# A change to a kernel

A Trainium2 kernel in raw Bass. Each change is traced through the code before it is run; then its result is given, and at the end why.

## The inputs

From the reference program:

~~~python
kernel_name = 'mk_perceiver_d2_seqx_r8_e2c65c'
~~~

The reference program's inputs, by name, type and shape:

~~~text
x: float32 [4, 128, 128]
ctx_1024: float32 [4, 2048, 128]
L0_xattn_Wq: float32 [128, 128]
L0_xattn_bq: float32 [128]
L0_xattn_Wk: float32 [128, 128]
L0_xattn_bk: float32 [128]
L0_xattn_Wv: float32 [128, 128]
L0_xattn_bv: float32 [128]
L0_xattn_Wo: float32 [128, 128]
L0_xattn_bo: float32 [128]
L0_attn_W_in: float32 [128, 512]
L0_attn_conv_w: float32 [256, 1, 4]
L0_attn_conv_b: float32 [256]
L0_attn_W_x: float32 [256, 40]
L0_attn_W_dt: float32 [8, 256]
L0_attn_b_dt: float32 [256]
L0_attn_A_log: float32 [256, 16]
L0_attn_D: float32 [256]
L0_attn_W_out: float32 [256, 128]
L0_ffn_w_gate: float32 [512, 128]
L0_ffn_w_up: float32 [512, 128]
L0_ffn_w_down: float32 [128, 512]
L1_xattn_Wg: float32 [128, 128]
L1_xattn_bg: float32 [128]
L1_xattn_Wo: float32 [128, 128]
L1_xattn_bo: float32 [128]
L1_attn_w_qkv: float32 [384, 128]
L1_attn_w_proj: float32 [128, 128]
L1_attn_b_proj: float32 [128]
L1_attn_rel_bias_table: float32 [32, 16]
L1_ffn_W1: float32 [512, 128]
L1_ffn_b1: float32 [512]
L1_ffn_W2: float32 [128, 512]
L1_ffn_b2: float32 [128]
~~~

## The kernel

This version passes the check below. Parts that the changes do not touch are left out, as marked.

~~~python
from contextlib import ExitStack
import concourse.bass as bass
from concourse import mybir
ALU = mybir.AluOpType
ACT = mybir.ActivationFunctionType
F32 = mybir.dt.float32
BF16 = mybir.dt.bfloat16
AX = mybir.AxisListType.X
P = 128
NB = 4
D = 128
T = NB * P
NH, HD = 16, 8
HG = 4
NG = NH // HG
KEYS = 2048
NC = KEYS // P
DH = 2
NS = 16
DTR = 8
CONV = 4
INNER = 512
IC = INNER // P
NDA = 4
# ... lines 25 to 33 left out
EARLY = [("x", T), ("ident", P), ("wqT", D), ("wkT", D), ("wvT", D)]
COLS = [("bq", 1), ("bk", 1), ("bv", 1), ("head_mask", HG), ("conv_b", DH), ("b_dt", DH), ("d_skip", DH),
        ("a_log", DH * NS), ("b1", IC), ("bg", 1), ("one_hot", BC), ("woT", D), ("head_rows", D)]
LATE = [("w_in", 4 * P), ("w_x", DH * DBC), ("w_dt", DH * P), ("w_out", DH * D), ("w_gateT", INNER),
        ("w_upT", INNER), ("w_downT", INNER), ("w1T", INNER), ("w2T", INNER), ("wgT", D), ("wo1", D),
        ("wqkvT", 3 * D), ("w_projT", D), ("bias_table", NH), ("bias_hot", 2 * P)]
ROWS = ["bo0", "bo1", "b_proj", "b2"]
LAG = 2
INVERSE, INVERSE_T, VALUES, SCALE, PROJECT, ADD, RSTD, NORM, TURN = 6, 7, 8, 9, 10, 11, 11, 12, 13
def due(t, stage):
    b = (t - stage) // NG
    return b if (t - stage) % NG == 0 and 0 <= b < NB else None
STEPS = NG * (NB - 1) + TURN + 1, 4 * NB
# ... lines 47 to 56 stand in the diff
        out[name] = (at, at + width)
        at += width
    return out, at
def two_layers(nc, early, cols, late, rows, ctx_T, taps, ctx, out):
    st = ExitStack()
    with st:
        def sb(name, shape, dt=F32):
            return st.enter_context(nc.sbuf_tensor(name, shape, dt))
        def sem(name):
# ... lines 66 to 75 left out
        def C(name, i=0, n=1):
            return cols_sb[:, co[name][0] + i:co[name][0] + i + n]
        def L(name):
            return late_sb[:, la[name][0]:la[name][1]]
        def row(name):
            return rows_sb[:, ROWS.index(name), :]
        ident = E("ident")
# ... lines 83 to 113 left out
        def turn(branch, shape, dt=F32, at=None):
# ... lines 115 to 118 left out
            at = used.get(branch, 0) if at is None else at
            used[branch] = at + words
            assert used[branch] <= REGION, (branch, used[branch])
            flat = region[:, at:at + words]
# ... lines 123 to 129 left out
        wz = turn("heads", [2, HG, NG, HG, HD], at=used["ssm"])
# ... lines 131 to 137 left out
        w_tap = turn("ssm", [CONV, DH * P])
        xn_pad = turn("ssm", [NB, CONV - 1 + P])
        used["ssm"] = loop_at + 4 * T
        sp = turn("ssm", [DH, 3, T])
        bc_rest = turn("ssm", [T])
        dt_low = turn("ssm", [T])
        state = turn("ssm", [3, T], at=loop_at)
        c_sb = turn("ssm", [2, T])
        read = turn("ssm", [3, T])
        skip = turn("skip", [DH, P], at=loop_at + 12 * T)
        y2 = turn("ssm", [DH, T])
# ... lines 149 to 158 stand in the diff
        wq = [sb(f"wq_{n}", [P, INNER], BF16) for n in w_names]
        w_pair = sb("w_pair", [2, 1])
        w_diag = sb("w_diag", [2, 2])
        q_abs = sb("q_abs", [P, NB])
        q_step = sb("q_step", [P, NB])
        q_inv = sb("q_inv", [P, NB])
        q_mul = sb("q_mul", [P, NB])
        q_gate = sb("q_gate", [P, NB])
        q_up = sb("q_up", [P, NB])
# ... lines 168 to 206 left out
        bank = [st.enter_context(nc.psum_tensor(f"bank{i}", [P, 512], F32)) for i in range(8)]
# ... lines 208 to 215 left out
        def sums_bank(v):
            return bank[2 if v == 2 * NB - 1 else 7]
        def turned_xn(n, b):
            at = bank[[7 - b % 2 * 4, 6 if b else 7, 5 + b % 2, 7 if b == 3 else b][n]]
            return at[:, 3 * P:4 * P] if n == 1 else at[:, b * P:b * P + P]
        def turned_xq(b):
            return bank[0 if b % 2 else 7][:, 0:P // 2].bitcast(BF16)
        def kv_bank(v, i):
# ... lines 224 to 230 stand in the diff
            bc_hi bc_parts dt_sb dt_ps sp_abs sp_exp dt_base delta delta_rest du du_rest read_last skip a_neg pads k_pads b_ps c_ps c_sb
            decay drive drive_pe b_tok_ps b_tok duT duT_sb du_B state read y y2 out_ps q_mul q_rnd h_mul h_rnd xq q_gate xqT xqT_sb gate_ps up_ps silu
            hid hq hqT hqT_sb down g_ps g_sb g_scores c_gate_ps c_gate row_max shift p2 p2T p2T_sb mix mix_sb
            fin ext ext_ps ext_row rng z_inv z_out xnT_all xq8 hid_ps hid_sb h_round h_clip h_q h_q_last down8""".split()
        S = {n: sem("s_" + n) for n in names}
        ctx_T_in = [sem(f"s_ctx_T_in{b}") for b in range(NB)]
        ctx_T_rest_in = sem("s_ctx_T_rest_in")
        ctx_in = [sem(f"s_ctx_in{b}") for b in range(NB)]
        def done(ins, name):
            return ins.then_inc(S[name], 1)
        block = st.enter_context(nc.Block())
        @block.sync
        def _(sp_):
            sp_.dma_start(early_sb[:, :], early).then_inc(S["early_in"], 16)
            for half, here in ((slice(0, NC // 2), ctx_T_in[0]), (slice(NC // 2, NC), ctx_T_rest_in)):
                sp_.dma_start(ctx_T_sb[:, 0, half, :], ctx_T[0][:, half, :]).then_inc(here, 16)
            sp_.dma_start(cols_sb[:, :], cols).then_inc(S["cols_in"], 16)
            for b in range(1, NB):
                sp_.dma_start(ctx_T_sb[:, b, :, :], ctx_T[b]).then_inc(ctx_T_in[b], 16)
            sp_.dma_start(rows_sb[:, :, :].rearrange("p r d -> p (r d)"),
# ... lines 251 to 256 stand in the diff
            sp_.wait_ge(S["state"], 2)
            skewed = bass.AP(bias_dram, 0, [[P * (REL + 2), NH], [REL + 2, P], [1, REL]])
            sp_.dma_start(skewed, bias_vec[:, None, 0:REL].to_broadcast([NH, P, REL])).then_inc(S["bias_out"], 16)
            sp_.wait_ge(S["bias_out"], 16)
            sp_.wait_ge(S["x_ready"], 3 * NB)
            by_query = bass.AP(bias_dram, P - 1, [[REL + 1, P], [P * (REL + 2), NH], [1, P]])
            sp_.dma_start(rel_bias[:, :, :], by_query).then_inc(S["bias_in"], 16)
            for b in (0, 2):
                sp_.wait_ge(S["x_ready"], 5 * NB + b + 1)
                sp_.dma_start(out[b], X[6][:, b, :]).then_inc(S["stored"], 16)
            sp_.wait_ge(S["stored"], 16 * NB)
        @block.gpsimd
        def _(pool):
# ... lines 270 to 274 left out
            done(pool.memset(ones[:, :], 1.0), "ones_set")
            link(pool.memset(wz[:, :, :, :, :, :].rearrange("p i j g k d -> p (i j g k d)"), 0.0))
            done(pool.memset(v_heads[:, :, :, :, :, :].rearrange("p b j g k d -> p (b j g k d)"), 0.0), "pads")
            done(pool.memset(xn_pad[:, :, 0:CONV - 1], 0.0), "pads")
            done(pool.memset(decay[:, :, 0:T:P], 0.0), "pads")
            pool.wait_ge(S["early_in"], 16)
            for i, name in enumerate(("wkT", "wvT")):
# ... lines 282 to 284 left out
            def add_bias(i, name):
                pool.wait_ge(S["rows_in"], 16)
                if i:
                    pool.wait_ge(S["x_ready"], NB * i)
                else:
                    pool.wait_ge(S["early_in"], 16)
                done(pool.tensor_tensor(xb[:, :, :], X[i], row(name)[:, None, :].to_broadcast([P, NB, D]), ALU.add),
                     "xb_ready")
            add_bias(0, "bo0")
            pool.wait_ge(S["late_in"], 16)
            pool.wait_ge(S["taps_in"], 16)
            for j in range(CONV):
                done(pool.tensor_tensor(w_tap[:, j, :], L("w_in")[:, 0:DH * P], w_tap[:, j, :], ALU.mult), "w_tap")
            pool.wait_ge(S["w_scaled"], 1)
            def quantise_weight(i):
# ... lines 300 to 302 left out
                link(pool.tensor_scalar(w_tmp[:, :], L(w_names[i]), w_inv[:, i:i + 1], ROUND, ALU.mult, ALU.add))
                link(pool.tensor_scalar(w_tmp[:, :], w_tmp[:, :], ROUND + top_q, ROUND - top_q, ALU.min, ALU.max))
                done(pool.tensor_scalar(wq[i][:, :], w_tmp[:, :], -ROUND, 1.0, ALU.add, ALU.mult), "w_quant")
# ... lines 306 to 309 left out
            done(pool.tensor_tensor(delta[:, 1, :], du[:, 1, :], sp[:, 1, 1, :], ALU.add), "delta_rest")
            pool.wait_ge(S["delta_rest"], 1)
            pool.wait_ge(S["u"], DH * len(SSM_GROUPS))
            done(pool.tensor_tensor(du[:, 1, :], delta[:, 1, :], u[:, 1, :], ALU.mult), "du_rest")
            for k in range(NS * DH - 1):
# ... lines 315 to 319 left out
                done(pool.tensor_tensor(read[:, k % 3, :], state[:, k % 3, :], c_sb[:, n % 2, :], ALU.mult), "read")
# ... lines 321 to 326 left out
        def _(act):
            steps = [0]
            def link(ins):
                done(ins, "act_step")
                steps[0] += 1
                act.wait_ge(S["act_step"], steps[0])
            def rsqrt_var(i, b):
                act.wait_ge(S["ln_mv"], NB * i + b + 1)
                link(act.activation(lnv[:, b:b + 1], mv[:, b, 1:2], ACT.Ln, bias=eps_col[:, :]))
                done(act.activation(rstd[:, b:b + 1], lnv[:, b:b + 1], ACT.Exp, scale=-0.5), "ln_rstd")
            def copy_xn_T(n, b):
                act.wait_ge(S["xnT"], NB * n + b + 1)
                dst = xn_pad[:, b, CONV - 1:] if n == 1 else xn_T[:, b * P:b * P + P]
                if n == 1:
                    act.wait_ge(S["pads"], 2)
                done(act.activation(dst, turned_xn(n, b), ACT.Copy), "xnT_sb")
            def keys(v):
                act.wait_ge(S["kv_ps"], 2 * v + 2 if v else 1)
                act.wait_ge(S["k_pads"], 1)
                for g in range(NG):
                    rows = slice(32 * g, 32 * g + 32)
                    ins = act.activation(k_groups[rows, g, v * P:v * P + P], bank[6][rows, 0:P], ACT.Identity,
                                         bias=C("bk")[rows, :])
                    if v == 0 and g < NG - 1:
                        done(ins, "k_first")
                done(ins, "k_sb")
            def values(v):
                act.wait_ge(S["kv_ps"], 2 * v + 2)
                done(act.activation(v_T[:, :], kv_bank(v, 1)[:, P:2 * P], ACT.Identity, bias=C("bv")), "vT_sb")
# ... lines 356 to 364 stand in the diff
            def gates(i):
                b0, b1, _, (gate_bank, at) = SSM_GROUPS[i]
                n = (b1 - b0) * P
                act.wait_ge(S["gates_ps"], i + 1)
                done(act.activation(gate[:, :, b0 * P:b1 * P],
                                    bank[gate_bank][:, at:at + DH * n].rearrange("p (h t) -> p h t", h=DH),
                                    ACT.Silu), "gate_sb")
            def heads_out(v):
                act.wait_ge(S["pv"], v + 1)
                if v >= 1:
                    act.wait_ge(S["attn"], v)
                done(act.activation(o_T[:, :], bank[5][:, 0:P], ACT.Copy), "o_sb")
            def self_keys(b):
                act.wait_ge(S["kv_ps"], 2 * NB + 1 + b // (NB - 1))
                for g in range(NG):
                    rows = slice(32 * g, 32 * g + 32)
                    ins = act.activation(k_groups[rows, g, b * P:b * P + P], bank[6][rows, b * P:b * P + P], ACT.Copy)
                done(ins, "k_sb")
            def attention(ph):
                for t in range(STEPS[ph]):
                    if ph == 0 and t % NG == 3 and t // NG + 1 < NB:
                        keys(t // NG + 1)
                    if t < 4 * NB:
# ... lines 388 to 394 left out
                        src = bank[t % 3][:, :].rearrange("p (h k) -> p h k", h=HG) if ph == 0 else neg_biased[:, t % 3]
                        for j in range(HG):
                            h = HG * g + j
                            ins = act.activation(probs[:, w % 4, j, :], src[:, j, :], ACT.Exp,
                                                 bias=neg_max[:, w % 4, j:j + 1], scale=1.0 if ph == 0 else -1.0,
# ... lines 400 to 418 left out
            act.wait_ge(S["early_in"], 16)
            act.wait_ge(S["eps_set"], 1)
# ... lines 421 to 426 left out
            act.wait_ge(S["cols_in"], 16)
            keys(0)
            copy_xn_T(0, 2)
            copy_xn_T(0, 3)
            done(act.activation(one_hot_b[:, :], C("one_hot", 0, BC), ACT.Copy), "consts")
            done(act.activation(ident_b[:, :], ident, ACT.Copy), "consts")
            done(act.activation(ident_255[:, :], ident[0:2 * IC, 0:2 * IC], ACT.Copy, scale=INV255), "consts")
            a_rates = a_neg[:, :, :].rearrange("p a n -> p (a n)")
            link(act.activation(a_rates, C("a_log", 0, DH * NS), ACT.Exp))
            done(act.activation(a_rates, a_rates, ACT.Copy, scale=-1.0), "a_neg")
            attention(0)
# ... lines 438 to 445 stand in the diff
            act.wait_ge(S["dbc_ps"], 1)
            done(act.activation(dt_low[96:96 + DTR, :], bank[6][96:96 + DTR, :], ACT.Copy), "dt_sb")
            done(act.activation(bc_parts[:, :], bank[6][0:3 * BC, :], ACT.Copy), "bc_hi")
            act.preload_act_table_set("natural_log_exp_and_others")
            for hf in range(DH):
                act.wait_ge(S["dt_ps"], hf + 1)
                done(act.activation(sp[:, hf, 0, :], bank[4 + hf][:, :], ACT.Abs, bias=C("b_dt", hf)), "sp_abs")
            for hf in range(DH):
                act.wait_ge(S["sp_abs"], hf + 1)
                link(act.activation(sp[:, hf, 2, :], sp[:, hf, 0, :], ACT.Exp, scale=-1.0))
                done(act.activation(sp[:, hf, 1, :], sp[:, hf, 2, :], ACT.Ln, bias=1.0), "sp_exp")
# ... lines 457 to 477 left out
            for k in range(NS * DH):
# ... lines 479 to 485 left out
                dst = decay[:, k % NDA, :].rearrange("p (b t) -> p b t", b=NB)[:, :, 1:]
                src = delta[:, hf, :].rearrange("p (b t) -> p b t", b=NB)[:, :, 1:]
                done(act.activation(dst, src, ACT.Exp, scale=a_neg[:, hf, n:n + 1]), "decay")
# ... lines 489 to 500 left out
            for b in range(NB):
                act.wait_ge(S["q_mul"], b // 2 + 1)
                done(act.activation(q_rnd[:, b, :], xn[:, b, :], ACT.Identity, scale=q_mul[:, b:b + 1],
                                    bias=round_col[:, :]), "q_rnd")
# ... lines 505 to 507 left out
            def silu(b):
                act.wait_ge(S["q_gate"], 1)
                act.wait_ge(S["gate_ps"], b + 1)
                done(act.activation(sw[:, b, :], bank[1 + b % 2][:, :], ACT.Silu, scale=q_gate[:, b:b + 1]), "silu")
            def round_hidden(b):
                act.wait_ge(S["h_mul"], b // 2 + 1)
                done(act.activation(h_rnd[:, b, :], hid[:, b, :], ACT.Identity, scale=h_mul[:, b:b + 1],
                                    bias=round_col[:, :]), "h_rnd")
# ... lines 516 to 557 left out
            for b in range(NB):
                act.wait_ge(S["shift"], b + 1)
                for g in range(4):
# ... lines 561 to 564 left out
                    done(act.activation(p2[:, b % 2, g, :], bank[g][:, :], ACT.Exp, bias=shift[:, b:b + 1],
# ... lines 566 to 583 left out
            for c in range(IC):
                act.wait_ge(S["hid_ps"], c + 1)
                done(act.activation(h_T[:, c, :], bank[c][:, :], ACT.Gelu, scale=zs[:, 0, 5:6],
                                    bias=C("b1", c)), "hid_sb")
            act.wait_ge(S["z_inv"], 2)
            for c in range(IC - 1):
                done(act.activation(h_r1[:, c, :], h_T[:, c, :], ACT.Identity, scale=zs[:, 1, 1:2], bias=round_col[:, :]),
                     "h_round")
            act.wait_ge(S["h_clip"], 1)
            done(act.activation(h_q[:, IC - 1, :], h_r2[:, IC - 1, :], ACT.Identity, bias=neg_round[:, :]), "h_q_last")
            for b in (1, 3):
                act.wait_ge(S["x_ready"], 5 * NB + b + 1)
                act.dma_start(out[b], X[6][:, b, :]).then_inc(S["stored"], 16)
        @block.vector
        def _(dve):
            steps = [0]
            def link(ins):
                done(ins, "dve_step")
                steps[0] += 1
                dve.wait_ge(S["dve_step"], steps[0])
            def mark(ins):
                done(ins, "dve_step")
                steps[0] += 1
                return steps[0]
            def after(step):
                dve.wait_ge(S["dve_step"], step)
# ... lines 610 to 614 left out
            def normed(i, b):
                dve.wait_ge(S["ln_rstd"], NB * i + b + 1)
                done(dve.tensor_scalar(xn[:, b, :], X[i][:, b, :], mv[:, b, 0:1], rstd[:, b:b + 1],
                                       ALU.subtract, ALU.mult), "xn")
            def place_values(b, src):
                src = src.rearrange("p (g j d) -> p g j d", g=NG, j=HG)
                for j in range(HG):
                    ins = dve.tensor_copy(v_heads[:, b, j, :, j, :], src[:, :, j, :])
                return ins
            def keys_values(v):
                dve.wait_ge(S["v_tok_ps"], v + 1)
                done(place_values(v, v_tok_at(v)), "v_sb")
            def reduce_weight(i):
                dve.wait_ge(S["late_in"], 16)
                done(dve.tensor_reduce(w_red[:, i:i + 1], L(w_names[i]), AX, ALU.add if i < 3 else ALU.max,
                                       apply_absolute_value=True), "w_red")
# ... lines 631 to 636 stand in the diff
            def weight_inverses():
                dve.wait_ge(S["w_all"], 1)
                link(dve.tensor_scalar(w_scale[:, 3:5], bank[6][:, 8:10], INV127, 1e-8, ALU.mult, ALU.max))
                done(dve.reciprocal(w_inv[:, :], w_scale[:, :]), "w_scaled")
            def queries(ph, b):
                dve.wait_ge(S["q_ps"], (2 if b else 1) if ph == 0 else 3 + b // (NB - 1))
                dve.wait_ge(S["cols_in"], 16)
                cols = slice(b * P, b * P + P)
                for j in range(HG):
                    if ph == 0:
                        ins = dve.tensor_scalar(q_heads[:, j, cols], bank[5][:, cols], C("bq"), C("head_mask", j),
                                                ALU.add, ALU.mult)
                    else:
                        ins = dve.tensor_scalar(q_heads[:, j, cols], bank[5][:, cols], C("head_mask", j), None,
                                                ALU.mult)
# ... lines 652 to 658 left out
            def scaled(v):
# ... lines 660 to 663 left out
                done(dve.tensor_tensor(attn_T[:, v % 2, :], o_T[:, :], sums_bank(v)[:, P:2 * P], ALU.mult), "attn")
            def inverse(v):
                dve.wait_ge(S["probs"], 4 * v + 4)
                if v >= 2:
                    dve.wait_ge(S["invT_ps"], v - 1)
                done(dve.reciprocal(inv_sum[:, v % 2, :], row_sum[:, v % 2, :]), "inv_sum")
            def inverse_turned(v):
                dve.wait_ge(S["invT_ps"], v + 1)
                if v >= 1:
                    dve.wait_ge(S["spread_ps"], v)
                done(dve.tensor_copy(inv_T[:, :], sums_bank(v)[0:NH, 0:P]), "invT_sb")
            def token_extremes(b):
# ... lines 676 to 681 stand in the diff
                    if t < 4 * NB:
                        w = ph * 16 + t
                        b, g = t // NG, t % NG
                        if ph == 0 and t == 3:
                            dve.wait_ge(S["pads"], 1)
                            keys_values(0)
                        dve.wait_ge(S["scores"], w + 1)
                        src = bank[t % 3][:, :].rearrange("p (h k) -> p h k", h=HG)
                        if ph == 0:
                            if w >= 4:
                                dve.wait_ge(S["probs"], w - 3)
                            done(dve.tensor_reduce(neg_max[:, w % 4, :], src, AX, ALU.max, negate=True), "neg_max")
                        else:
                            dve.wait_ge(S["bias_in"], 16)
                            dve.wait_ge(S["probs"], w - 2)
                            for j in range(HG):
                                ins = dve.tensor_tensor_reduce(neg_biased[:, t % 3, j, :], src[:, j, :],
                                                               rel_bias[:, HG * g + j, :], -1.0, HIGHEST,
                                                               ALU.add, ALU.min, neg_max[:, w % 4, j:j + 1])
# ... lines 701 to 713 left out
                    if due(t, ADD) is not None:
# ... lines 715 to 718 left out
                        done(dve.tensor_tensor(X[i_out][:, b, :], bank[5][:, 2 * P:3 * P], xb[:, b, :], ALU.add),
# ... lines 720 to 726 left out
                        inverse(ph * NB + due(t, INVERSE))
                    if due(t, INVERSE_T) is not None:
                        inverse_turned(ph * NB + due(t, INVERSE_T))
                    if ph == 0 and t % NG == 0 and 0 < t // NG < NB:
                        keys_values(t // NG)
                    if ph == 0 and WEIGHTS <= t < WEIGHTS + 5:
                        reduce_weight(t - WEIGHTS)
                    if ph == 0 and t == WEIGHTS + 5:
# ... lines 735 to 740 stand in the diff
                dve.wait_ge(S["ext_ps"], 2 * i + 2)
                link(dve.tensor_reduce(rng[:, i, :], bank[7][:, 256:256 + 2 * IC].rearrange("p (m c) -> p m c", m=2),
                                       AX, ALU.max))
            def affine_step(i):
                z = zs[:, i, :]
                link(dve.tensor_scalar(z[:, 0:1], rng[:, i, 0:1], rng[:, i, 1:2], 1e-8, ALU.add, ALU.max))
                done(dve.reciprocal(z[:, 1:2], z[:, 0:1]), "z_inv")
                dve.wait_ge(S["z_inv"], i + 1)
            def affine_bounds(i, w):
                z = zs[:, i, :]
                at = mark(dve.tensor_scalar(z[:, 7:8], rng[:, i, 1:2], z[:, 1:2], 255.0, ALU.mult, ALU.mult))
                done(dve.tensor_tensor(z[:, 5:6], z[:, 0:1], w_scale[:, w:w + 1], ALU.mult), "z_out")
                after(at)
                link(dve.tensor_scalar(z[:, 2:3], z[:, 7:8], ROUND, ROUND, ALU.add, ALU.max))
                link(dve.tensor_scalar(z[:, 6:7], z[:, 2:3], ROUND + 255.0, -1.0, ALU.min, ALU.mult))
                mark(dve.tensor_scalar(z[:, 3:4], z[:, 6:7], 2.0 * ROUND, None, ALU.add))
                link(dve.tensor_scalar(z[:, 4:5], z[:, 6:7], 2.0 * ROUND, 255.0, ALU.add, ALU.add))
            done(dve.memset(eps_col[:, :], EPS), "eps_set")
# ... lines 759 to 761 left out
            dve.wait_ge(S["early_in"], 16)
# ... lines 763 to 777 left out
            for hf in range(DH):
                dve.wait_ge(S["sp_abs"], hf + 1)
                ins = dve.tensor_scalar(du[:, hf, :], bank[4 + hf][:, :], C("b_dt", hf), 0.0, ALU.add, ALU.max)
# ... lines 781 to 783 left out
            done(dve.tensor_tensor(delta[:, 0, :], du[:, 0, :], sp[:, 0, 1, :], ALU.add), "delta")
            dve.wait_ge(S["delta"], 1)
            dve.wait_ge(S["u"], DH * (len(SSM_GROUPS) - 1) + 1)
            done(dve.tensor_tensor(du[:, 0, :], delta[:, 0, :], u[:, 0, :], ALU.mult), "du")
            def drive(k):
# ... lines 789 to 794 left out
                done(dve.tensor_tensor(bank[3 + k % 3][:, :], du[:, hf, :], bank[spread_bank(n)][:, :], ALU.mult), "drive")
            dve.wait_ge(S["du"], 1)
            drive(0)
            for k in range(NS * DH):
# ... lines 799 to 811 left out
                done(dve.tensor_tensor_scan(state[:, k % 3, :], decay[:, k % NDA, :], bank[3 + k % 3][:, :], 0.0,
                                            ALU.mult, ALU.add), "state")
# ... lines 814 to 817 left out
            done(dve.tensor_tensor(read[:, last % 3, :], state[:, last % 3, :], c_sb[:, (NS - 1) % 2, :], ALU.mult),
                 "read_last")
            dve.wait_ge(S["gate_sb"], len(SSM_GROUPS))
            for hf in range(DH):
                dve.wait_ge(S["y"], DH * (NS - 1) + hf + 1)
                done(dve.tensor_tensor(y2[:, hf, :], bank[6 + hf][:, :], gate[:, hf, :], ALU.mult), "y2")
            for b in range(NB):
                dve.wait_ge(S["out_ps"], b + 1)
                done(dve.tensor_tensor(X[2][:, b, :], bank[b][:, 0:P], X[1][:, b, :], ALU.add), "x_ready")
                moments(2, b)
            def token_steps(src, size, step, inv, mul, pair, ready, between=()):
                cols = slice(2 * pair, 2 * pair + 2)
                between = list(between) + [None] * 3
                at = mark(dve.tensor_reduce(size[:, cols], src[:, cols, :], AX, ALU.max, apply_absolute_value=True))
                if between[0]:
                    between[0]()
                after(at)
                at = mark(dve.tensor_scalar(step[:, cols], size[:, cols], 1e-5, None, ALU.max))
                if between[1]:
                    between[1]()
                after(at)
                at = mark(dve.reciprocal(inv[:, cols], step[:, cols]))
                if between[2]:
                    between[2]()
                after(at)
                done(dve.tensor_scalar(mul[:, cols], inv[:, cols], 127.0, None, ALU.mult), ready)
# ... lines 844 to 851 left out
            done(dve.tensor_scalar(q_gate[:, :], q_step[:, :], w_scale[:, 0:1], INV127, ALU.mult, ALU.mult), "q_gate")
            link(dve.tensor_scalar(q_up[:, :], q_step[:, :], w_scale[:, 1:2], INV127, ALU.mult, ALU.mult))
            for b in range(NB):
                dve.wait_ge(S["q_rnd"], b + 1)
                done(dve.tensor_scalar(xq[:, b, :], q_rnd[:, b, :], -ROUND, None, ALU.add), "xq")
            def hidden(b):
                dve.wait_ge(S["silu"], b + 1)
                dve.wait_ge(S["up_ps"], b + 1)
                done(dve.scalar_tensor_tensor(hid[:, b, :], bank[3 + b % 2][:, :], q_up[:, b:b + 1], sw[:, b, :],
                                              ALU.mult, ALU.mult), "hid")
            def rounded(b):
                dve.wait_ge(S["h_rnd"], b + 1)
                done(dve.tensor_scalar(hq[:, b, :], h_rnd[:, b, :], -ROUND, None, ALU.add), "hq")
# ... lines 865 to 871 left out
            link(dve.tensor_scalar(h_out[:, :], h_step[:, :], w_scale[:, 2:3], INV127, ALU.mult, ALU.mult))
            rounded(2)
            rounded(3)
            for b in range(NB):
                dve.wait_ge(S["down"], b + 1)
                done(dve.scalar_tensor_tensor(X[3][:, b, :], bank[7 if b % 2 else 0][:, 0:D], h_out[:, b:b + 1],
                                              X[2][:, b, :], ALU.mult, ALU.add), "x_ready")
# ... lines 879 to 885 left out
            def shifts(b):
                dve.wait_ge(S["row_max"], 4 * b + 4)
                link(dve.tensor_reduce(top[:, b:b + 1], row_max[:, b, :], AX, ALU.max))
                link(dve.tensor_tensor(top_c[:, b:b + 1], top[:, b:b + 1], c_gate[:, b:b + 1], ALU.add))
                done(dve.tensor_tensor(shift[:, b:b + 1], c_gate[:, b:b + 1], top_c[:, b:b + 1], ALU.subtract), "shift")
            def finish_gated(b):
                dve.wait_ge(S["p2"], 4 * b + 4)
                link(dve.tensor_reduce(sums[:, b:b + 1], part_sum[:, b, :], AX, ALU.add))
# ... lines 894 to 896 left out
                done(dve.scalar_tensor_tensor(X[4][:, b, :], bank[7][:, 128 + (b % 2) * P:256 + (b % 2) * P],
                                              inv[:, b:b + 1], xb[:, b, :], ALU.mult, ALU.add), "x_ready")
# ... lines 899 to 929 left out
            def late_normed(b):
                dve.wait_ge(S["ln_rstd"], 5 * NB + b + 1)
                done(dve.tensor_scalar(xn[:, b, :], late_proj(b), mv[:, b, 0:1], rstd[:, b:b + 1],
                                       ALU.subtract, ALU.mult), "xn")
# ... lines 934 to 950 left out
            rounded_at = mark(dve.tensor_scalar(t1, bank[6][:, :], zs[:, 0, 1:2], ROUND, ALU.mult, ALU.add))
            affine_bounds(0, 3)
            after(rounded_at)
            link(dve.tensor_scalar(t2, t1, zs[:, 0, 3:4], zs[:, 0, 4:5], ALU.max, ALU.min))
            done(dve.tensor_scalar(xq_T[:, :], t2, -ROUND, None, ALU.add), "xq8")
# ... lines 956 to 963 left out
            rounded_at = mark(dve.tensor_scalar(h_r1[:, last, :], h_T[:, last, :], zs[:, 1, 1:2], ROUND,
                                                ALU.mult, ALU.add))
            affine_bounds(1, 4)
            def clip(c):
                if c == last:
                    after(rounded_at)
# ... lines 970 to 972 left out
                return done(ins, "h_clip") if c == last else mark(ins)
            def quantised(c):
                done(dve.tensor_scalar(h_q[:, c, :], h_r2[:, c, :], -ROUND, None, ALU.add), "h_q")
            first_at = clip(0)
            clip(last)
            after(first_at)
            quantised(0)
            for c in (1, 2):
                after(clip(c))
# ... lines 982 to 984 left out
            for b in range(NB):
                dve.wait_ge(S["down8"], b + 1)
                done(dve.scalar_tensor_tensor(X[6][:, b, :], bank[3 + b][:, 0:D], zs[:, 1, 5:6], xb[:, b, :],
                                              ALU.mult, ALU.add), "x_ready")
        @block.tensor
        def _(pe):
            def mm(dst, lhsT, rhs, start=True, stop=True):
                return pe.matmul(dst, lhsT, rhs, start=start, stop=stop)
            def turn_xn(i, n, b):
# ... lines 994 to 1006 left out
                done(pe.transpose(turned_xn(n, b), xn[:, b, :], ident), "xnT")
            def keep_warm(n, at):
                for _ in range(n):
                    mm(bank[at][:, 0:2 * P], ones[:, :].bitcast(BF16)[:, 0:P], ones[:, :].bitcast(BF16))
            def keys_values(v, i):
# ... lines 1012 to 1015 left out
                for j in range(HG):
                    pe.wait_ge(ctx_T_rest_in if v == 0 and j >= HG // 2 else ctx_T_in[v], 16)
                    for g in range(NG):
                        ins = mm(kv_bank(v, i)[32 * g:32 * g + 32, i * P:i * P + P],
                                 wz[:, i, j, g].rearrange("p k d -> p (k d)"),
                                 ctx_T_sb[:, v, NG * j + g, :], j == 0, j == HG - 1)
                done(ins, "kv_ps")
            def turn_values(v):
                pe.wait_ge(S["k_sb"], v + 1)
                pe.wait_ge(S["vT_sb"], v + 1)
                done(pe.transpose(v_tok_at(v), v_T[:, :], ident), "v_tok_ps")
            def weight_sums():
                pe.wait_ge(S["v_sb"], NB)
                pe.wait_ge(S["late_in"], 16)
                pe.wait_ge(S["ones_set"], 1)
# ... lines 1031 to 1036 stand in the diff
                done(mm(bank[6][:, 8:10], ones[0:2, :], w_diag[:, :]), "w_all")
            def channels(i, part):
# ... lines 1039 to 1044 stand in the diff
                                 L("w_in")[:, (DH + hf) * P:(DH + hf + 1) * P], xn_pad[:, b0:b1, CONV - 1:])
                    done(ins, "gates_ps")
                    return
                pe.wait_ge(S["w_tap"], CONV)
                conv_bank, col = conv_at[part]
                for j in range(CONV):
                    ins = mm(bank[conv_bank][:, col:col + n], w_tap[:, j, part * P:part * P + P],
                             xn_pad[:, b0:b1, j:j + P], j == 0, j == CONV - 1)
                done(ins, "conv_ps")
            def self_queries_keys(b0, b1):
                cols = slice(b0 * P, b1 * P)
                pe.wait_ge(S["xnT_sb"], 3 * NB + b1)
                if b0:
                    pe.wait_ge(S["q_heads"], NB + b0)
                    pe.wait_ge(S["k_sb"], NB + b0)
                done(mm(bank[5][:, cols], L("wqkvT")[:, 0:D], xn_T[:, cols]), "q_ps")
                done(mm(bank[6][:, cols], L("wqkvT")[:, D:2 * D], xn_T[:, cols]), "kv_ps")
            def self_values():
                pe.wait_ge(S["xnT_sb"], 4 * NB)
                for b in range(NB):
                    ins = mm(bank[7][:, b * P:b * P + P], xn_T[:, b * P:b * P + P], L("wqkvT")[:, 2 * D:3 * D])
                done(ins, "v_ps")
            def turn_probs(w):
# ... lines 1068 to 1072 left out
                for j in range(HG):
                    ins = pe.transpose(bank[3 + w % 2][:, j * P:j * P + P], probs[:, w % 4, j, :], ident)
                done(ins, "probs_T_ps")
            def turn_inverse(ph, b):
# ... lines 1077 to 1086 left out
                done(pe.transpose(sums_bank(v)[0:NH, 0:P], inv_sum[:, v % 2, :], ident), "invT_ps")
            def heads(ph, b):
# ... lines 1089 to 1096 left out
                for j in range(HG):
                    for g in range(NG):
                        ins = mm(bank[5][32 * g:32 * g + 32, 0:P],
# ... lines 1100 to 1102 left out
            def spread_inverse(ph, b):
                v = ph * NB + b
                pe.wait_ge(S["invT_sb"], v + 1)
                done(mm(sums_bank(v)[:, P:2 * P], C("head_rows", 0, D)[0:NH, :], inv_T[:, :]), "spread_ps")
            def attention(ph):
                w_o = C("woT", 0, D) if ph == 0 else L("w_projT")
                for t in range(STEPS[ph]):
                    if t < 4 * NB:
# ... lines 1111 to 1118 left out
                        for j in range(HG):
                            ins = mm(bank[t % 3][:, j * P:j * P + P],
# ... lines 1121 to 1127 left out
                    if ph == 0 and t == 1:
                        pe.wait_ge(S["xnT_sb"], NB)
                        done(mm(bank[5][:, P:T], E("wqT"), xn_T[:, P:T]), "q_ps")
# ... lines 1131 to 1145 left out
                    if ph == 0:
                        for group, part in CHANNELS.get(t, ()):
                            channels(group, part)
# ... lines 1149 to 1154 left out
                    if due(t, PROJECT) is not None:
                        v = ph * NB + due(t, PROJECT)
                        pe.wait_ge(S["attn"], v + 1)
                        done(mm(bank[5][:, 2 * P:3 * P], attn_T[:, v % 2, :], w_o), "proj")
                    if ph == 0 and t == WEIGHTS + 5:
                        weight_sums()
                    if ph == 0 and t == WEIGHTS + 6:
                        spread_maxima()
            pe.wait_ge(S["ones_set"], 1)
            keep_warm(FILLS["early_in"], 7)
            pe.wait_ge(S["early_in"], 16)
            pe.wait_ge(S["wz"], HG)
            turn_xn(0, 0, 0)
            turn_xn(0, 0, 1)
            pe.wait_ge(S["xnT_sb"], 1)
# ... lines 1170 to 1177 stand in the diff
                    pe.wait_ge(S["u"], DH * i + hf + 1)
                    ins = mm(bank[6][0:DBC, cols], L("w_x")[:, hf * DBC:(hf + 1) * DBC], u[:, hf, cols],
                             hf == 0, hf == DH - 1)
            done(ins, "dbc_ps")
            pe.wait_ge(S["dt_sb"], 1)
            for hf in range(DH):
                done(mm(bank[4 + hf][:, :], L("w_dt")[96:96 + DTR, hf * P:hf * P + P], dt_low[96:96 + DTR, :]), "dt_ps")
            keep_warm(FILLS["bc_parts"], 7)
            pe.wait_ge(S["bc_parts"], 2)
            pe.wait_ge(S["consts"], 2)
            def spread_b(n):
# ... lines 1189 to 1192 left out
                else:
                    pe.wait_ge(S["gate_sb"], len(SSM_GROUPS))
                if n not in BY_PE:
                    done(mm(bank[spread_bank(n)][:, :], one_hot_b[0:3 * BC, n:n + 1].to_broadcast([3 * BC, P]),
                            bc_parts[:, :]), "b_ps")
            def spread_c(n):
                if n >= 1:
                    pe.wait_ge(S["c_sb"], n)
                done(mm(bank[2][:, :], one_hot_b[0:3 * BC, NS + n:NS + n + 1].to_broadcast([3 * BC, P]),
                        bc_parts[:, :]), "c_ps")
            def tokens_of_b():
                pe.wait_ge(S["dt_base"], 1)
                for b in range(NB):
                    for hf in range(DH):
                        ins = mm(bank[5][:, b * NS:b * NS + NS], u[:, hf, b * P:b * P + P],
                                 L("w_x")[:, hf * DBC:hf * DBC + NS], hf == 0, hf == DH - 1)
                done(ins, "b_tok_ps")
            def turn_du(hf):
# ... lines 1211 to 1214 left out
                for b in range(NB):
                    ins = pe.transpose(bank[1][:, b * P:b * P + P], du[:, hf, b * P:b * P + P], ident)
                done(ins, "duT")
            def drive(k):
# ... lines 1219 to 1221 left out
                for b in range(NB):
                    ins = pe.transpose(bank[3 + k % 3][:, b * P:b * P + P], du_B[:, b, hf, :], ident)
# ... lines 1224 to 1230 left out
            for hf in range(DH):
                mm(bank[6 + hf][:, :], skip[:, hf, :], u[:, hf, :], True, False)
            for k in range(NS * DH):
# ... lines 1234 to 1248 left out
                done(mm(bank[6 + hf][:, :], ident, read[:, k % 3, :], False, n == NS - 1), "y")
            for hf in range(DH):
                pe.wait_ge(S["y2"], hf + 1)
                for b in range(NB):
                    ins = mm(bank[b][:, 0:P], y2[:, hf, b * P:b * P + P],
                             L("w_out")[:, hf * D:hf * D + D], hf == 0, hf == DH - 1)
# ... lines 1255 to 1261 left out
            def gate_up(b):
# ... lines 1263 to 1266 left out
                done(mm(bank[1 + b % 2][:, :], xq_T[:, b * P:b * P + P], wq[0][:, :]), "gate_ps")
                if b >= 2:
                    pe.wait_ge(S["hid"], b - 1)
                done(mm(bank[3 + b % 2][:, :], xq_T[:, b * P:b * P + P], wq[1][:, :]), "up_ps")
# ... lines 1271 to 1278 left out
            def down(b):
# ... lines 1280 to 1283 left out
                for c in range(IC):
                    ins = mm(bank[7 if b % 2 else 0][:, 0:D], hq_T[:, b, c, :], wq[2][:, c * P:c * P + P],
# ... lines 1286 to 1306 left out
            def gated_queries(b):
# ... lines 1308 to 1310 left out
                done(mm(bank[4 + b % 2][:, b * P:b * P + P], L("wgT"), xn_T[:, b * P:b * P + P]), "g_ps")
            def gated_scores(b, g):
                if b >= 1:
                    pe.wait_ge(S["p2"], 4 * (b - 1) + g + 1)
                done(mm(bank[g][:, :], g_T[:, b * P:b * P + P],
                        ctx_T_sb[:, b, 4 * g:4 * g + 4, :].rearrange("p c k -> p (c k)")), "g_scores")
            def mix(b, g):
# ... lines 1318 to 1322 left out
                for c in range(4):
                    ins = mm(bank[6][:, (b % 2) * P:(b % 2) * P + P], ctx_sb[:, b, HG * c + g, :], p2_T[:, w % 4, c, :],
                             g == 0 and c == 0, g == 3 and c == 3)
                done(ins, "mix")
            def project_mix(b):
# ... lines 1328 to 1332 left out
                done(mm(bank[7][:, 128 + (b % 2) * P:256 + (b % 2) * P], mix_T[:, b % 2, :], L("wo1")), "fin")
# ... lines 1334 to 1343 left out
            for b in range(NB):
                ins = mm(bank[7][:, b:b + 1], xn_T[:, b * P:b * P + P], C("bg"))
# ... lines 1346 to 1349 left out
            for b in range(NB):
                for g in range(4):
# ... lines 1352 to 1355 left out
                    for c in range(4):
                        ins = pe.transpose(bank[4 + w % 2][:, c * P:c * P + P], p2[:, b % 2, g, c * P:c * P + P], ident)
# ... lines 1358 to 1371 left out
            def late_project(b):
# ... lines 1373 to 1375 left out
                mm(late_proj(b), ident, xb[:, b, :], True, False)
                pe.wait_ge(S["attn"], v + 1)
                done(mm(late_proj(b), attn_T[:, v % 2, :], L("w_projT"), False, True), "proj")
            def turn_last_xn(b):
                pe.wait_ge(S["xn"], 5 * NB + b + 1)
                ins = pe.transpose(bank[6][:, b * P:b * P + P], xn[:, b, :], ident)
                if b == NB - 1:
                    done(ins, "xnT_all")
            def extremes(i):
                pe.wait_ge(S["ext"], NB + i)
                done(pe.transpose(bank[7][0:2 * IC, 384:512], ext[:, i, :, :].rearrange("p m c -> p (m c)"), ident),
                     "ext_ps")
                pe.wait_ge(S["ext_row"], i + 1)
                done(mm(bank[7][:, 256:256 + 2 * IC], ext_row[:, i:i + 1].to_broadcast([2 * IC, P]), ident_255[:, :]),
# ... lines 1390 to 1401 left out
            pe.wait_ge(S["consts"], 3)
# ... lines 1403 to 1406 left out
            for c in range(IC):
                done(mm(bank[c][:, :], wq[3][:, c * P:c * P + P], xq_T[:, :]), "hid_ps")
            extremes(1)
            for i, c in enumerate((0, 1, IC - 1, 2)):
# ... lines 1411 to 1414 left out
                for b in range(NB):
                    ins = mm(bank[3 + b][:, 0:D], h_q[:, c, b * P:b * P + P], wq[4][:, c * P:c * P + P],
# ... lines 1417 to 1431 left out
def packed(inputs):
    import numpy as np
    a = {k: np.asarray(v) for k, v in inputs.items()}
    def rows_of(m, at=0):
        out = np.zeros((P, m.shape[1]), np.float32)
        out[at:at + m.shape[0]] = m
# ... lines 1438 to 1440 left out
    def col(v):
# ... lines 1442 to 1453 left out
    early = {"x": a["x"].transpose(1, 0, 2).reshape(P, T), "ident": np.eye(P, dtype=np.float32),
             "wqT": a["L0_xattn_Wq"].T, "wkT": a["L0_xattn_Wk"].T, "wvT": a["L0_xattn_Wv"].T}
    cols = {"bq": col(a["L0_xattn_bq"]), "bk": col(a["L0_xattn_bk"]), "bv": col(a["L0_xattn_bv"]), "head_mask": head_mask,
            "conv_b": col(a["L0_attn_conv_b"]),
            "b_dt": col(a["L0_attn_b_dt"]), "d_skip": col(a["L0_attn_D"]), "a_log": by_chunk(a["L0_attn_A_log"]),
            "b1": col(a["L1_ffn_b1"]), "bg": col(a["L1_xattn_bg"]), "one_hot": one_hot,
            "woT": a["L0_xattn_Wo"].T, "head_rows": head_rows}
    late = {"w_in": a["L0_attn_W_in"], "w_x": by_chunk(w_x), "w_dt": rows_of(a["L0_attn_W_dt"], 96),
# ... lines 1462 to 1467 left out
    return {
        "early": np.ascontiguousarray(np.concatenate([early[n] for n, _ in EARLY], 1)),
        "cols": np.ascontiguousarray(np.concatenate([cols[n] for n, _ in COLS], 1)),
        "late": np.ascontiguousarray(np.concatenate([late[n] for n, _ in LATE], 1)),
        "rows": np.ascontiguousarray(np.concatenate(rows)),
        "ctx_T": np.ascontiguousarray(context.reshape(NB, P, NG, HG, D).transpose(0, 4, 3, 2, 1).reshape(NB, D, NC, P)),
        "taps": np.ascontiguousarray(a["L0_attn_conv_w"].reshape(DH * P, CONV).T.reshape(-1)),
        "ctx": np.ascontiguousarray(context),
    }
def kernel(**inputs):
    import concourse.bacc as bacc
    from concourse.bass_utils import run_bass_kernel_spmd
    arrays = packed(inputs)
# ... lines 1481 to 1486 left out
~~~

## The check

Each version is built for the chip and then run in the instruction-level simulator with its race detector on. The run must end, and the outputs must be finite and agree with the reference within bounds. A version can fail by a data race, a semaphore race, a deadlock, NaN or inf, wrong values, a read of memory that it has not written, or a refusal by the build. The simulator fills memory that was never written with NaN and refuses most reads of bytes that still belong to an earlier tile. The race detector takes semaphore waits and drains, with what follows from them, as order. Queue order serves between TensorE's matmuls and transposes, except in the row-tile case below; on another engine it does not order a compute instruction's write after an earlier compute instruction's read, whatever the distance. It also counts as data races, when nothing orders them, two engines on one PSUM bank and 32-partition quadrant, reads included; two matmuls from different row tiles of one tiling mode into one bank and quadrant; and two Pool instructions in which different Q7 cores both read or both write the same 16 partitions, the cores being counted from each operand's start partition. A wait on an engine's compute instruction covers its earlier compute instructions. Most reads of SBUF or PSUM bytes last written under another tensor's name are refused, padding included.

## Change 1, to the kernel above

~~~diff
--- before.py
+++ after.py
@@ -47,10 +47,12 @@
 BY_PE = tuple(range(5, NS, 2))
 WEIGHTS = 9
 LAST_TURN, LAST_QK = 2, 6
-CHANNELS = {17: [(0, 0)], 18: [(0, 1)], 23: [(0, "gates"), (1, "gates")], 25: [(1, 0), (1, 1)]}
+CHANNELS = {18: [(0, "inputs")], 20: [(0, "gates")], 22: [(1, "inputs")]}
+CONVOLVE = {18: (0, 3), 19: (0, 1), 22: (1, 3), 23: (1, 1)}
 FILLS = {"early_in": 20, "bc_parts": 16, "hidden": 12, "hidden_rest": 12, "swiglu_out": 4}
-SSM_GROUPS = [(0, 2, [(0, 0), (0, 2 * P)], (1, 0)), (2, 3, [(2, 0), (2, P)], (2, 2 * P)),
+SSM_GROUPS = [(0, 2, [(0, 0), (0, 2 * P)], (1, 0)), (2, 3, [(2, 0), (2, P)], (4, 2 * P)),
               (3, 4, [(3, 0), (5, 0)], (4, 0))]
+LAST_GROUP = len(SSM_GROUPS) - 1
 def places(fields):
     at, out = 0, {}
     for name, width in fields:
@@ -149,10 +151,12 @@
         du_T = turn("ssm", [NB, DH, P])
         du_B = turn("ssm", [NB, DH, P])
         b_tok = sb("b_tok", [P, NB, NS])
+        tap_cols = sb("tap_cols", [P, CONV * DH])
         w_red = sb("w_red", [P, 5])
         w_scale = sb("w_scale", [P, 5])
         w_inv = sb("w_inv", [P, 5])
         w_tmp = sb("w_tmp", [P, INNER])
+        tap_rows = w_tmp[0:CONV * DH, 0:P]
         q_heads = turn("heads", [HG, T], at=8960)
         probs_T = turn("heads", [2 * NG, HG, P])
         w_names = ["w_gateT", "w_upT", "w_downT", "w1T", "w2T"]
@@ -224,7 +228,7 @@
             return bank[4 if v == 0 and i == 1 else 6]
         def v_tok_at(v):
             return bank[6 if v else 4][:, 2 * P:3 * P]
-        names = """taps_in early_in cols_in late_in rows_in bias_out bias_in stored consts ones_set eps_set act_step dve_step
+        names = """taps_in tap_rows_in tap_cols xi_ps conv_sb early_in cols_in late_in rows_in bias_out bias_in stored consts ones_set eps_set act_step dve_step
             pool_step w_red w_diag w_all w_scaled w_quant bias_vec bias_sb ln_mv ln_rstd xn xnT xnT_sb x_ready
             xb_ready q_ps q_heads wz kv_ps k_first k_sb vT_sb v_tok_ps v_ps v_sb scores neg_max probs probs_T_ps
             probs_T_sb pv inv_sum invT_ps invT_sb spread_ps o_sb attn proj gates_ps conv_ps w_tap u gate_sb dbc_ps
@@ -251,6 +255,7 @@
                           rows.partition_broadcast(P)).then_inc(S["rows_in"], 16)
             sp_.dma_start(late_sb[:, :], late).then_inc(S["late_in"], 16)
             sp_.dma_start(w_tap[:, :, :].rearrange("p j c -> p (j c)"), taps.partition_broadcast(P)).then_inc(S["taps_in"], 16)
+            sp_.dma_start(tap_rows, taps.rearrange("(r p) -> r p", p=P)).then_inc(S["tap_rows_in"], 16)
             for b in range(NB):
                 sp_.dma_start(ctx_sb[:, b, :, :], ctx[b].rearrange("(p r) d -> p r d", r=NC)).then_inc(ctx_in[b], 16)
             sp_.wait_ge(S["bias_sb"], 1)
@@ -356,9 +361,15 @@
             def channel_inputs(i):
                 b0, b1, conv_at, _ = SSM_GROUPS[i]
                 n = (b1 - b0) * P
+                if i < LAST_GROUP:
+                    act.wait_ge(S["conv_sb"], i + 1)
+                    for hf in range(DH):
+                        cols = slice(b0 * P, b1 * P)
+                        done(act.activation(u[:, hf, cols], u[:, hf, cols], ACT.Silu, bias=C("conv_b", hf)), "u")
+                    return
                 for hf in range(DH):
                     shared = conv_at[0][0] == conv_at[1][0]
-                    act.wait_ge(S["conv_ps"], DH * i + (DH if shared else hf + 1))
+                    act.wait_ge(S["conv_ps"], DH if shared else hf + 1)
                     at, col = conv_at[hf]
                     done(act.activation(u[:, hf, b0 * P:b1 * P], bank[at][:, col:col + n], ACT.Silu,
                                         bias=C("conv_b", hf)), "u")
@@ -438,8 +449,8 @@
             channel_inputs(0)
             channel_inputs(1)
             gates(0)
+            channel_inputs(2)
             gates(1)
-            channel_inputs(2)
             gates(2)
             for hf in range(DH):
                 done(act.activation(skip[:, hf, :], ident, ACT.Copy, scale=C("d_skip", hf)), "skip")
@@ -631,6 +642,7 @@
             def weight_sums():
                 dve.wait_ge(S["bias_vec"], 1)
                 done(dve.tensor_copy(bias_vec[:, :], bank[6][0:NH, 2 * P:4 * P]), "bias_sb")
+                done(dve.tensor_copy(tap_cols[:, :], bank[6][:, 16:16 + CONV * DH]), "tap_cols")
                 link(dve.tensor_reduce(w_pair[:, :], bank[6][0:2, P:2 * P], AX, ALU.max))
                 link(dve.tensor_scalar(w_scale[:, 0:3], bank[6][:, 0:3], 1.0 / (INNER * D), 1e-5, ALU.mult, ALU.max))
                 done(dve.tensor_scalar(w_diag[:, :], ident[0:2, 0:2], w_pair[:, 0:1], None, ALU.mult), "w_diag")
@@ -676,6 +688,29 @@
                 dve.wait_ge(S["xn"], 5 * NB + b + 1)
                 dve.tensor_reduce(ext[:, 0, 0, b:b + 1], xn[:, b, :], AX, ALU.max)
                 done(dve.tensor_reduce(ext[:, 0, 1, b:b + 1], xn[:, b, :], AX, ALU.min, negate=True), "ext")
+            conv_at_step = {}
+            def convolve(i, first):
+                b0, b1, conv_at, _ = SSM_GROUPS[i]
+                n = (b1 - b0) * P
+                if first == CONV - 1:
+                    dve.wait_ge(S["tap_cols"], 1)
+                    dve.wait_ge(S["xi_ps"], i + 1)
+                for j in (first, first - 1):
+                    lag = CONV - 1 - j
+                    for hf in range(DH):
+                        at, col = conv_at[hf]
+                        src = bank[at][:, col:col + n].rearrange("p (b t) -> p b t", b=b1 - b0)
+                        dst = u[:, hf, b0 * P:b1 * P].rearrange("p (b t) -> p b t", b=b1 - b0)
+                        if lag:
+                            after(conv_at_step[hf])
+                            ins = dve.scalar_tensor_tensor(dst[:, :, lag:], src[:, :, 0:P - lag], tap_cols[:, j * DH + hf:j * DH + hf + 1],
+                                                           dst[:, :, lag:], ALU.mult, ALU.add)
+                        else:
+                            ins = dve.tensor_scalar(dst, src, tap_cols[:, j * DH + hf:j * DH + hf + 1], None, ALU.mult)
+                        if j == 0 and hf == DH - 1:
+                            done(ins, "conv_sb")
+                        else:
+                            conv_at_step[hf] = mark(ins)
             def attention(ph):
                 i_out = 1 if ph == 0 else 5
                 for t in range(STEPS[ph]):
@@ -735,6 +770,8 @@
                         weight_sums()
                     if ph == 0 and t == WEIGHTS + 6:
                         weight_inverses()
+                    if ph == 0 and t in CONVOLVE:
+                        convolve(*CONVOLVE[t])
             def range_of_all(i):
                 dve.wait_ge(S["ext_ps"], 2 * i + 1)
                 done(dve.tensor_reduce(ext_row[:, i:i + 1], bank[7][0:2 * IC, 384:512], AX, ALU.max), "ext_row")
@@ -1031,6 +1068,8 @@
                 pe.wait_ge(S["w_red"], 5)
                 mm(bank[6][:, 0:3], ones[:, :], w_red[:, 0:3])
                 pe.transpose(bank[6][0:2, P:2 * P], w_red[:, 3:5], ident)
+                pe.wait_ge(S["tap_rows_in"], 16)
+                mm(bank[6][:, 16:16 + CONV * DH], tap_rows, ident[0:CONV * DH, 0:CONV * DH])
                 done(mm(bank[6][0:NH, 2 * P:4 * P], L("bias_table")[0:NBUCKET, :], L("bias_hot")[0:NBUCKET, :]), "bias_vec")
             def spread_maxima():
                 pe.wait_ge(S["w_diag"], 1)
@@ -1039,6 +1078,11 @@
                 b0, b1, conv_at, (gate_bank, at) = SSM_GROUPS[i]
                 n = (b1 - b0) * P
                 pe.wait_ge(S["xnT_sb"], NB + b1)
+                if part == "inputs":
+                    for hf, (at, col) in enumerate(conv_at):
+                        ins = mm(bank[at][:, col:col + n], L("w_in")[:, hf * P:hf * P + P], xn_pad[:, b0:b1, CONV - 1:])
+                    done(ins, "xi_ps")
+                    return
                 if part == "gates":
                     for hf in range(DH):
                         ins = mm(bank[gate_bank][:, at + hf * n:at + hf * n + n],
@@ -1170,8 +1214,8 @@
             done(mm(bank[5][:, 0:P], E("wqT"), xn_T[:, 0:P]), "q_ps")
             keys_values(0, 0)
             attention(0)
-            for part in (0, 1, "gates"):
-                channels(2, part)
+            for group, part in ((2, 0), (2, 1), (1, "gates"), (2, "gates")):
+                channels(group, part)
             for i, (b0, b1, _, _) in enumerate(SSM_GROUPS):
                 cols = slice(b0 * P, b1 * P)
                 for hf in range(DH):
~~~

### Trace

1. The hunks, in order.
- Constants: CHANNELS becomes {18: (0,"inputs"), 20: (0,"gates"), 22: (1,"inputs")}. CONVOLVE is new. The gate place of group 1 moves from bank 2 column 256 to bank 4 column 256. LAST_GROUP = 2.
- Buffers: tap_cols [128, 8] is new; tap_rows is w_tmp[0:8, 0:128].
- Names: semaphores tap_rows_in, tap_cols, xi_ps, conv_sb.
- Sync: one more DMA, taps into tap_rows.
- ACT channel_inputs: groups 0 and 1 do Silu in place on u after conv_sb; group 2 waits conv_ps 1 and 2.
- ACT order: channel_inputs(2) now comes before gates(1).
- DVE: weight_sums copies bank 6 columns 16:24 to tap_cols; convolve is added and called at t = 18, 19, 22, 23.
- PE: weight_sums gains a matmul into bank 6 columns 16:24; channels gains "inputs"; after the loop the order is (2,0), (2,1), (1,"gates"), (2,"gates").

2. Are the tap numbers right? The host packs taps as conv_w.reshape(256, 4).T.reshape(-1), so element j*256 + hf*128 + p sits at row j*2 + hf, column p of "(r p) -> r p". The matmul has lhsT [8, 128] and an 8x8 identity as rhs, giving out [128, 8] with column j*2 + hf. The read `tap_cols[:, j * DH + hf:...]` uses the same index. DRAM to SBUF on 8 partitions is an ordinary DMA, and the operands start at partition 0.

3. Can w_tmp be overwritten under tap_rows? Pool writes w_tmp after `pool.wait_ge(S["w_scaled"], 1)`. The chain before it is: PE waits tap_rows_in 16, runs the tap matmul, then the bias_vec matmul. DVE waits bias_vec 1 and issues w_diag. PE waits w_diag and issues w_all. DVE waits w_all and issues w_scaled. Pool's write therefore follows both the DMA and the matmul. The name stays w_tmp, so no foreign bytes are read.

4. Bank 6 around the tap matmul. Columns 0:3, 128:256 and 256:512 belong to the neighbouring outputs, and 16:24 is free of them. Each matmul there is a complete group, so cleared written-bits cost nothing. DVE reads after bias_vec, and the next PE write to bank 6 in this sequence, columns 8:10, waits w_diag, which DVE issues after the tap_cols copy. Row tiles all start at row 0. This closes.

5. Group 0 inputs at t = 18, bank 0. The last scores user of bank 0 is t = 15 (15 % 3 = 0), read by ACT for probs 16. PE turns probs with LAG = 2, at t = 17 for w = 15; the body of turn_probs is left out, but that transpose reads probs and is the place for its wait. The passing kernel already wrote bank 0 at t = 17, and the new write is a step later with that step's waits issued before it. The wait xnT_sb >= 4 + 2 = 6 is met by the turn of b = 1 at t = 4 + 13 = 17. Group 1 at t = 22 needs 7, and b = 2 is turned at t = 21. No cycle shows: DVE's convolve is last in its step and needs only xi_ps 1 from PE's t = 18, or xi_ps 2 from t = 22.

6. convolve by hand. (0, 3): j = 3, lag 0, tensor_scalar writes all of dst for hf 0 and hf 1, each marked. For j = 2, lag 1, `after(conv_at_step[hf])` precedes dst[1:] += src[0:127] * tap. (0, 1): j = 1 lag 2, then j = 0 lag 3; the last instruction is hf 1 and raises conv_sb. The sum is tap[j] * x[t - (3 - j)], and the zero pad accounts for skipped columns. Group 1 begins again with j = 3, which refreshes both steps. One input is PSUM, the others SBUF, so the rule of one PSUM tensor input holds. conv_sb reaches 1 and 2, matching ACT's i + 1. ACT's in-place Silu follows conv_sb, whose wait covers DVE's earlier instructions.

7. Counts. conv_ps is now raised only by (2,0) and (2,1), to 1 and 2, matching `DH if shared else hf + 1` with banks 3 and 5. S["u"] still reaches 6 in the order of groups 0, 1, 2. The declaration of u is left out, so whether DVE's earlier write meets live attention bytes cannot be judged here.

8. Gate banks. Group 0: bank 1, columns 0:512, written at t = 20; the last scores there were t = 13. Group 1: n = 128, bank 4, columns 256:512. Group 2: bank 4, columns 0:256. The columns are disjoint, but both groups now share bank 4 on all 128 partitions. Does anything keep ACT's read of one apart from PE's write of the other?

9. PE after the loop issues (2,0) to bank 3, (2,1) to bank 5, then (1,"gates") to bank 4 with gates_ps going 1 to 2, then (2,"gates") to bank 4 with gates_ps going 2 to 3. The only wait in front of the last pair is `pe.wait_ge(S["xnT_sb"], NB + b1)` = 8, already met by (2,0). ACT runs channel_inputs(2), whose highest wait is conv_ps 2, raised before either gate matmul. Then gates(1) executes `act.wait_ge(S["gates_ps"], i + 1)` = 2 and reads `bank[gate_bank][:, at:at + DH * n]`, which is bank 4 columns 256:512. That wait is met by the (1,"gates") increment, with the (2,"gates") matmuls still free to run.

10. Is there another order in either direction? For the read to follow group 2's write, ACT would need gates_ps 3, and that wait comes only in gates(2), later on the queue. For the write to follow the read, PE would need gate_sb or a later ACT semaphore before (2,"gates"); none stands there, and the waits on u come after it. So a TensorE write and a ScalarE read of bank 4, in all four quadrants, are unordered. The Trainium skill's PSUM page says such a pair collides by bank and quadrant even at disjoint columns, and may return wrong data.

11. Did the old layout have the same gap? Old group 1 gates sat in bank 2 with its own convolutions. channel_inputs(1) waited for conv_ps 4, raised after every PE write of that bank, and ACT reached gates(1) only later. Group 2 used banks 3, 5 and 4, so PE never wrote the bank ACT was reading. The move to bank 4 removes that separation, and the conv_ps waits no longer cover the gate writes.

12. Bank 4 later: dt_ps writes it after dt_sb, which ACT issues behind gates(2). That part is ordered.

13. Weighing: tap transport, convolution arithmetic, counts and progress all close on printed lines; u's placement stays unseen. The one fault found is the unordered pair in bank 4, present whatever the timing because no semaphore path connects the two. The forecast is a data race between PE's group 2 gate matmuls and ACT's gates(1).

Verdict before the run: it fails with a data race (chance of passing: 5 in 100).

### Result

The version failed with a data race.

~~~text
PsumBankConflict: PSUM bank conflict (core 0): Activation READ(bank4) and the earlier PE WRITE(bank4) both use PSUM bank 4, partitions 0-31, and nothing orders them: the earlier instruction is PE instruction #389 and engine Activation is only synchronized with PE instructions through #387.
Prior Instruction I-2713 :  PE Matmult out=[dt.float32@bank4_set+128:[[512, 128], [1, 128]]] in=[dt.float32@region_set+7564:[[15104, 128], [1, 128]], dt.float32@late_sb_set+384:[[4832, 128], [1, 128]]] start_tensor_calc=True stop_tensor_calc=True tile_size=(128, 128) tile_position=(0, 0)  update:S[s_gates_ps]++1
Current Instruction I-485 : ACT Activation wait:S[s_gates_ps]>=2 out=[dt.float32@region_set+3328:[[15104, 128], [512, 2], [1, 128]]] in=[dt.float32@bank4_set+256:[[512, 128], [1, 256]], 0, 1, 0] func=ActivationFunctionType.Silu  update:S[s_gate_sb]++1
~~~

## Trying a fix

Steps 9 and 10 found this fault: the Activation read is gates(1), waiting for s_gates_ps>=2, which covers PE through #387; PE #389 is a group 2 gate matmul into bank4. Having gates(1) wait for the third increment orders both writes first, without holding PE.

~~~diff
--- before.py
+++ after.py
@@ -377,5 +377,5 @@
                 b0, b1, _, (gate_bank, at) = SSM_GROUPS[i]
                 n = (b1 - b0) * P
-                act.wait_ge(S["gates_ps"], i + 1)
+                act.wait_ge(S["gates_ps"], len(SSM_GROUPS) if i else 1)
                 done(act.activation(gate[:, :, b0 * P:b1 * P],
                                     bank[gate_bank][:, at:at + DH * n].rearrange("p (h t) -> p h t", h=DH),
~~~

Both gate groups are written to bank 4 before gates(1) reads it, and the next write there follows dt_sb, which ACT raises after gates(2). PE needs nothing from gates(1) to reach count 3, so no deadlock arises; group 0 keeps its wait for 1. The remaining risk is a hidden second fault, chiefly the unseen placement of u, which DVE now writes during attention. A pass is still the likelier result. Chance of passing: 84 in 100.

The patched version passed the check.

The run confirms that, with `gates(1)` waiting for 3, the check finds no fault in the whole version, the placement of u included. It does not prove any hunk alone, and the patched version was not run on a chip. The patch cures the fault and gives up only the overlap of `gates(1)` with group 2's gate matmuls. A PE wait for `gate_sb` of 2 before `(2, "gates")` would also order the pair.

## Why change 1 failed

The deciding rule goes by bank and 32-partition quadrant, reads included, as the message and the Trainium skill's PSUM page have it; disjoint columns do not separate a TensorE write from a ScalarE read. Before the change, group 1's gates lay in bank 2, which group 2's PE writes did not touch.

A chip would be exposed too: the PSUM page reports a collision error, with wrong data for the reader, when such accesses overlap. Not run on a chip here.

The trace in hindsight. Steps 9 and 10 decided it.

Two side claims are false. Step 5 says convolve "needs only xi_ps 1"; the code also has `dve.wait_ge(S["tap_cols"], 1)`, met by DVE's own copy at t = 14. Step 9 gives the wait before "the last pair" as 8; group 1's is 4 + 3 = 7, group 2's is 4 + 4 = 8. Neither alters the finding.

Step 5 leaned on the left-out body of `turn_probs`, and step 7 left u's placement open. The patched version passes with both unchanged, which settles them for the checker only.

To carry over. When a change moves one PSUM output into a bank that another output already uses, check that each read there is ordered against every TensorE write to that bank and quadrant, even at disjoint columns. Either order serves: the reader waits for the write, or the write waits for the read.
